# A change to a kernel

A Trainium2 kernel in raw Bass for eight cores. Each change is traced through the code before it is run; then its result is given, and at the end why.

## The inputs

The reference program's inputs, by name, type and shape, before any split over the cores:

~~~text
L0_attn_x: float32 [8, 2048, 1024]
L0_attn_time_decay: float32 [64]
L0_attn_time_first: float32 [64]
L0_attn_key_w: float32 [64, 1024]
L0_attn_value_w: float32 [64, 1024]
L0_attn_output_w: float32 [1024, 64]
L0_attn_time_shift_gates: float32 [1024]
L0_attn_ln_w: float32 [1024]
L0_attn_ln_b: float32 [1024]
L0_ffn_W1: float32 [4096, 1024]
L0_ffn_b1: float32 [4096]
L0_ffn_W2: float32 [1024, 4096]
L0_ffn_b2: float32 [1024]
L1_attn_W_x: float32 [2048, 1024]
L1_attn_b_x: float32 [2048]
L1_attn_W_dt: float32 [1024, 1024]
L1_attn_b_dt: float32 [1024]
L1_attn_A_log: float32 [1024]
L1_ffn_weight: float32 [1024, 1024]
~~~

## The kernel

This version passes the check below. Parts that the changes do not touch are left out, as marked.

~~~python
import contextlib
import numpy as np
import ml_dtypes
import concourse.bass as bass
import concourse.mybir as mybir
from concourse.bass_utils import run_bass_kernel_spmd
F32 = mybir.dt.float32
BF16 = mybir.dt.bfloat16
FP8 = mybir.dt.float8e4
I32 = mybir.dt.int32
Alu = mybir.AluOpType
Act = mybir.ActivationFunctionType
# ... lines 13 to 20 left out
B, S, D, N, FF = 8, 2048, 1024, 64, 4096
DC = D // 128
J = FF // 128
G = 4
GW = S // G
TT = GW // 128
class Chain:
    def __init__(self, sem):
        self.sem, self.n = sem, 0
    def __call__(self, ins):
        ins.then_inc(self.sem, 1)
        self.n += 1
        return self.n
def build_core():
    nc = bass.Bass("TRN2", target_bir_lowering=False)
    ins, outs = {}, {}
    def I(name, shape, dt=F32):
        ins[name] = nc.dram_tensor(name, shape, dt, kind="ExternalInput").ap()
        return ins[name]
    x_in = I("x", [S, D])
    xT = I("xT", [D, S])
    w1p = I("w1p", [128, J * 1024])
    w2p = I("w2p", [128, J * 1024])
    l1p = I("l1p", [128, 32 * 1024])
    kvt = I("kvt", [128, 2 * DC * N])
    owt = I("owt", [N, D])
# ... lines 47 to 52 left out
    outs["outT"] = nc.dram_tensor("outT", [D, S], F32, kind="ExternalOutput").ap()
    outT = outs["outT"]
    with contextlib.ExitStack() as EX:
        E = EX.enter_context
        fence = E(nc.sbuf_tensor("fence", [128, 212800], mybir.dt.uint8))
        BASE = 16512
        ZU = 1024
        XB = ZU + 32 * 4096
        Y = XB + 4 * 8192
        YT = Y + 8192
        YX = YT + 9 * 2048
        CB = YX + 3 * 2048 + 2 * 2048 + 2048 + 4096 + 2048
        HOLE = ZU + 31 * 4096 + 3072
        def at(name, off, shape, dt):
            return nc.alloc_sbuf_tensor_at(name, shape, dt, offset=BASE + off)
        w1all = at("w1f", ZU, [128, J * 1024], F32)
        w1f = [w1all[:, 1024 * p:1024 * (p + 1)] for p in range(J)]
        w1q = [at("w1q%d" % p, ZU + 4096 * p - 1024, [128, 1024], FP8) for p in range(J)]
        hq = [at("hq%d" % p, ZU + 4096 * p, [128, GW], BF16) for p in range(J)]
# ... lines 72 to 79 stand in the diff
        x1n = (at("x1n0", YT, [128, D], F32), at("x1n1", YT + 4 * 2048, [128, D], F32))
        xn1t = at("xn1tok", YT + 2 * 2048, [128, D], BF16)
        qt = at("qtok", YT + 3 * 2048, [128, D], BF16)
        xr = [at("xring%d" % k, YX + 2048 * k, [128, GW], F32) for k in range(3)]
        sg = [at("sgate%d" % k, YX + 3 * 2048 + 2048 * k, [128, GW], F32) for k in range(2)]
# ... lines 85 to 91 stand in the diff
        xtok = [at("xtok%d" % k, YX + 2048 * k, [128, D], BF16) for k in range(2)]
        xs = [at("xs%d" % k, YX + 4096 + 1024 * k, [128, GW], BF16) for k in range(2)]
        mixt = [at("mixt%d" % k, YX + 6144 + 2048 * k, [128, GW], F32) for k in range(2)]
        sqx = [at("sqx%d" % k, YX + 10240 + 1024 * k, [128, GW], BF16) for k in range(2)]
        kvs = at("kvs", YX + 12288, [128, 2 * DC * N], F32)
        AT = {n: at("at_" + n, YT + 2048 * i, [N, GW], F32) for i, n in
              enumerate(("msq", "rs", "kr", "vr", "kv", "st"))}
        o = CB
        identb = at("identb", o, [128, 128], BF16)
# ... lines 101 to 106 left out
        absc = at("absc", o + 2176, [128, 80], F32)
        bst = at("bst", o + 2496, [128, 48], F32)
        mv = at("mv", o + 2688, [128, 8], F32)
        rs4 = at("rs4", o + 2720, [128, 8], F32)
# ... lines 111 to 114 left out
        b2v, b1v = vp[:, 32:40], vp[:, 40:72]
        tdv, tfv = vp[0:N, 72:73], vp[0:N, 73:74]
        bdt, bx = vp[:, 74:82], vp[:, 82:98]
        gsig, gsig1m, aneg, atmp = sm[:, 0:8], sm[:, 8:16], sm[:, 16:24], sm[:, 24:32]
# ... lines 119 to 126 left out
        ps = E(nc.psum_tensor("ps", [128, 4096], F32))
        def bank(b):
            return ps[:, 512 * b:512 * (b + 1)]
        def pair(b):
            return ps[:, 512 * b:512 * (b + 2)]
# ... lines 132 to 146 stand in the diff
        s_sum, s_scm, s_scd = sem("wsum"), sem("scale_mm"), sem("scale_ready")
        s_tw1, s_td1, s_tw, s_td = sem("w1_int"), sem("w1_tern"), sem("w_int"), sem("w_tern")
        s_f1, s_gelu, s_f2, s_silu = sem("ffn1_mm"), sem("gelu"), sem("ffn2_mm"), sem("ep_silu")
        s_o, s_t, s_x1, s_cast = sem("o_mm"), sem("ep_mul"), sem("ep_add"), sem("x1_bf")
        s_t1s, s_bn2, s_rs2, s_nm2 = sem("ln2_tr_stat"), sem("ln2_stat"), sem("ln2_rstd"), sem("ln2_nmr")
        s_t1, s_n1, s_n2, s_amx = sem("ln2_tr"), sem("ln2_norm"), sem("ln2_norm_bf"), sem("ln2_amax")
        s_q1, s_q2, s_dg, s_rho = sem("q_round"), sem("q_bf"), sem("rho_diag"), sem("rho_mm")
        s_t2, s_t3, s_e2, s_e3, s_rrow = sem("xn1_tr"), sem("q_tr"), sem("xn1_evac"), sem("q_evac"), sem("rho_row")
        s_l1 = sem("l1_mm")
        s_z, s_bt, s_ct, s_E, s_dA = sem("z_out"), sem("b_out"), sem("c_out"), sem("e_held"), sem("dta")
        s_cc = sem("c_min")
        s_ez, s_ln, s_alp, s_tanh, s_gate = sem("exp_z"), sem("dt_made"), sem("alpha"), sem("tanh_c"), sem("gate")
        s_v, s_h, s_abv, s_abh, s_y = sem("v_made"), sem("h_scan"), sem("abs_v"), sem("abs_h"), sem("y_made")
        s_c = sem("dve_chain")
# ... lines 161 to 171 stand in the diff
            c, w = b // 4, b % 4
            return 48 + (c, 8 + c, 16 + c, 24 + c)[w]
        def act_abs(i):
# ... lines 175 to 202 stand in the diff
                        e.wait_ge(s_td, q - 32 + 1)
                    elif q < 96:
                        if act_abs(q - 64):
                            e.wait_ge(s_absa, n_abs(q - 64, True))
# ... lines 207 to 209 left out
                        e.wait_ge(s_td, q - 64 + 1)
                i = r % 32
                src = (w2p if r < 64 else l1p)[:, i * 1024:(i + 1) * 1024]
                e.dma_start(out=stg[k][:], in_=src).then_inc(s_S[k], 16)
# ... lines 214 to 219 stand in the diff
                    m = e.matmul(ps[0:N, 128 + h:129 + h], kvs[:, h * 512 + c * N:h * 512 + (c + 1) * N], lnb[:, c:c + 1],
                                 start=(c == 0), stop=(c == DC - 1))
            m.then_inc(s_su, 1)
            e.wait_ge(s_d0, 1)
            for h in range(2):
                for c in range(DC):
# ... lines 226 to 246 stand in the diff
                    st, sp = c == 0, c == DC - 1
                    n = a * DC + c
                    e.wait_ge(s_xs, n + 1)
                    e.matmul(bank(kb)[0:N, :], kvp[:, c * N:(c + 1) * N], xs[n % 2][:], start=st, stop=sp)
                    e.matmul(bank(kb + 1)[0:N, :], kvp[:, 512 + c * N:512 + (c + 1) * N], xs[n % 2][:], start=st, stop=sp)
                    e.matmul(bank(kb + 2)[0:N, :], oned[:], xs[n % 2][:], start=st, stop=sp)
                    e.matmul(bank(kb + 3)[0:N, :], oned[:], sqx[n % 2][:], start=st, stop=sp)._wait_ge(s_sq, n + 1).then_inc(s_kvm, 1)
            def scale(b, n, k):
                e.matmul(ps[:, 512 * b:512 * b + 1], onesf[:], wsum[n], start=True, stop=True)._wait_ge(s_sum, k + 1).then_inc(s_scm, 1)
            scale(3, "w1", 0)
            def ffn1(g, p):
# ... lines 258 to 265 left out
                m.then_inc(s_f1, 1)
            def ffn2(g, c):
                b = 4 + c % 2
                if c >= 2:
                    e.wait_ge(s_silu, g * DC + c - 1)
                else:
                    e.wait_ge(s_gelu, (g + 1) * J)
                for j in range(J):
                    m = e.matmul(bank(b), w2q[j][:, c * 128:(c + 1) * 128], hq[j][:], start=(j == 0), stop=(j == J - 1))
                m.then_inc(s_f2, 1)
            def omm(g, c, b):
                i = g * DC + c
                e.wait_ge(s_silu, i + 1)
                if c >= 2 and g:
                    e.wait_ge(s_t, i - 1)
                e.matmul(bank(b), owb[:, c * 128:(c + 1) * 128], states[:, g * GW:(g + 1) * GW], start=True, stop=True).then_inc(s_o, 1)
# ... lines 282 to 299 left out
            def tr_stat(g, tt):
# ... lines 301 to 303 left out
                if tt == 0:
                    e.wait_ge(s_cast, (g + 1) * DC)
                    e.wait_ge(s_t, (g + 1) * DC)
# ... lines 307 to 319 left out
            def tr_back(g, tt, q):
                if q:
                    e.wait_ge(s_e2, 4 * g + tt + 1)
                elif tt:
                    e.wait_ge(s_e3, 4 * g + tt)
                src = qt if q else xn1t
                e.wait_ge(s_q2 if q else s_n2, 4 * g + tt + 1)
                for c in range(DC):
                    m = e.matmul(ps[:, 3072 + 128 * c:3072 + 128 * (c + 1)], src[:, c * 128:(c + 1) * 128], identb[:],
                                 start=True, stop=True)
                m.then_inc(s_t3 if q else s_t2, 1)
                if q:
                    e.matmul(ps[:, 1536 + 128 * tt:1536 + 128 * (tt + 1)], onesf[:], diag[:], start=True, stop=True)._wait_ge(
                        s_dg, 4 * g + tt + 1).then_inc(s_rho, 1)
            def ln2_at(g, p):
                if 4 <= p < 8:
# ... lines 336 to 345 stand in the diff
            scale(3, "w2", 1)
            e.wait_ge(s_scd, 2)
            for j in range(J):
                e.wait_ge(s_td, j + 1)
                if j == 0:
                    e.wait_ge(s_gelu, J)
                for c in range(DC):
                    m = e.matmul(bank(c), w2q[j][:, c * 128:(c + 1) * 128], hq[j][:], start=(j == 0), stop=(j == J - 1))
                    if j == J - 1:
# ... lines 355 to 361 stand in the diff
                    ln2_at(g - 1, p)
                    if g == 1 and p < 3:
                        e.wait_ge(s_t, p + 1)
                    if g == 3 and p == 0:
                        e.wait_ge(s_xback, 16)
# ... lines 367 to 372 stand in the diff
                        scale(4, WN[k], k)
                        e.wait_ge(s_scd, k + 1)
                e.wait_ge(s_e3, 4 * g)
                e.wait_ge(s_rrow, g)
                e.wait_ge(s_gelu, (g + 1) * J)
                for c in range(DC):
                    if c >= 2:
                        omm(g, c - 2, 6 + c % 2)
# ... lines 381 to 383 left out
                omm(g, 7, 7)
            for p in range(J):
                ln2_at(G - 1, p)
            e.wait_ge(s_e3, 4 * G)
            e.wait_ge(s_rrow, G)
            for c in range(DC):
                l1(G - 1, c)
        @blk.vector
        def _(e):
            e.memset(c_eps, 1e-5)
# ... lines 394 to 399 stand in the diff
            n = dv(e.tensor_scalar(netf, etf, -1.0, None, Alu.mult)._wait_ge(s_a0, 6))
            e.tensor_copy(bvv, ps[0:N, 129:130])._wait_ge(s_su, 1)
            e.wait_ge(s_c, n)
            e.tensor_mul(ekb, netf, ps[0:N, 128:129])
            for c in range(DC):
                for h in range(2):
# ... lines 406 to 412 stand in the diff
                for h in range(2):
# ... lines 414 to 456 stand in the diff
                    s_mt, n + 1).then_inc(s_xs, 1)
            def post(a, st):
                kb = 4 * (a % 2)
                if st == 0:
# ... lines 461 to 463 left out
                    e.tensor_sub(AT["rs"][:], bank(kb + 3)[0:N, :], AT["msq"][:])._wait_ge(s_am, 4 * a + 1).then_inc(s_dp, 1)
                elif st == 1:
                    if a:
                        e.wait_ge(s_dp, 4 * a - 1)
                    e.tensor_mul(AT["kr"][:], bank(kb)[0:N, :], AT["rs"][:])._wait_ge(s_am, 4 * a + 3).then_inc(s_dp, 1)
                    n = dv(e.tensor_mul(AT["vr"][:], bank(kb + 1)[0:N, :], AT["rs"][:]))
                    return n
                elif st == 2:
                    e.wait_ge(s_c, dv.n)
                    e.scalar_tensor_tensor(AT["kv"][:], AT["vr"][:], bvv, AT["kr"][:], Alu.add, Alu.mult)._wait_ge(
                        s_am, 4 * a + 4).then_inc(s_dp, 1)
                    if a:
                        e.wait_ge(s_stb, a)
                        n = dv(e.tensor_copy(stc, AT["st"][:, GW - 1:GW]))
# ... lines 478 to 488 stand in the diff
            def scale(n, k, src, numel, eps, op1):
                m = dv(e.tensor_reduce(wsum[n], src, AxX, Alu.add))
                e.wait_ge(s_c, m)
                e.nop().then_inc(s_sum, 1)
                return lambda b: scale2(n, k, b, numel, eps, op1)
            def scale2(n, k, b, numel, eps, op1):
                m = dv(e.tensor_scalar(wscl[n], ps[:, 512 * b:512 * b + 1], 1.0 / numel, eps, Alu.mult, op1)._wait_ge(s_scm, k + 1))
                e.reciprocal(wrec[n], wscl[n])._wait_ge(s_c, m).then_inc(s_scd, 1)
# ... lines 497 to 503 left out
            def clip(T):
                r = 32 + T if T < 32 else 64 + T
                dst = w2q[T] if T < 32 else l1q[T - 32]
                e.tensor_scalar(dst[:], stg[s_slot(r)].bitcast(I32)[:], 1.0, -1.0, Alu.min, Alu.max, saturate=False)._wait_ge(
                    s_tw, T + 1).then_inc(s_td, 1)
            def absw(col, r, s):
                e.tensor_reduce(absc[:, col:col + 1], stg[s_slot(r)][:], AxX, Alu.add, apply_absolute_value=True)._wait_ge(
                    s_S[s_slot(r)], s_cnt(r)).then_inc(s, 1)
            for p in range(J):
                clip1(p)
                if p in (1, 3, 5):
                    post(G - 1, (p - 1) // 2)
                absw(16 + p, p, s_abs2)
            e.wait_ge(s_abs2, 32)
            scale("w2", 1, absc[:, 16:48], D * FF, 1e-8, Alu.max)(3)
            for T in range(32):
# ... lines 520 to 530 stand in the diff
                if k:
                    e.wait_ge(s_alp, k)
                e.wait_ge(s_rrow, g + 1)
                e.scalar_tensor_tensor(L["z"][:], bank(0), wscl["dt"], rrow[:], Alu.mult, Alu.mult)._wait_ge(s_l1, 4 * k + 1).then_inc(s_z, 1)
                e.scalar_tensor_tensor(L["bu"][:], bank(1), wscl["x"], rrow[:], Alu.mult, Alu.mult)._wait_ge(s_l1, 4 * k + 2).then_inc(s_bt, 1)
                n = dv(e.tensor_scalar(L["bu"][:], L["bu"][:], bx[:, c:c + 1], 5.0, Alu.add, Alu.min)._wait_ge(s_bt, k + 1))
                if k >= 2:
                    e.wait_ge(s_acc[k % 2], 16 * (k // 2))
                e.scalar_tensor_tensor(cb[:], bank(2), wscl["x"], rrow[:], Alu.mult, Alu.mult)._wait_ge(s_l1, 4 * k + 3).then_inc(s_ct, 1)
                e.tensor_scalar(cb[:], cb[:], bx[:, 8 + c:9 + c], 5.0, Alu.add, Alu.min)._wait_ge(s_ct, k + 1).then_inc(s_cc, 1)
                e.tensor_scalar(L["z"][:], L["z"][:], E_LO, E_HI, Alu.max, Alu.min)._wait_ge(s_ez, k + 1).then_inc(s_E, 1)
                return n
            def l1_rec_a(g, c, n):
                k = g * DC + c
                e.tensor_scalar(L["al"][:], L["z"][:], aneg[:, c:c + 1], -10.0, Alu.mult, Alu.max)._wait_ge(s_ln, k + 1).then_inc(s_dA, 1)
                e.wait_ge(s_c, n)
                return dv(e.scalar_tensor_tensor(L["bu"][:], L["bu"][:], -5.0, L["z"][:], Alu.max, Alu.mult))
            def l1_rec_b(g, c, n):
                k = g * DC + c
                e.wait_ge(s_c, n)
                e.tensor_mul(L["v"][:], L["al"][:], L["bu"][:])._wait_ge(s_alp, k + 1).then_inc(s_v, 1)
                if k:
                    e.wait_ge(s_y, k)
                e.tensor_tensor_scan(L["h"][:], L["al"][:], L["v"][:], hcar[:, c:c + 1] if g else 0.0, Alu.mult, Alu.add)._wait_ge(
# ... lines 555 to 557 left out
            def l1_tail(g, c, n):
# ... lines 559 to 561 left out
                m = dv(e.scalar_tensor_tensor(L["ha"][:], L["ha"][:], P_MIN, L["v"][:], Alu.max, Alu.max)._wait_ge(s_abh, k + 1))
                e.wait_ge(s_c, m)
                m = dv(e.tensor_tensor_scan(L["ha"][:], L["al"][:], L["ha"][:], mcar[:, c:c + 1] if g else 1.0, Alu.mult, Alu.is_ge))
# ... lines 565 to 568 left out
                m2 = dv(e.scalar_tensor_tensor(cb[:], cb[:], -T5, L["h"][:], Alu.max, Alu.mult)._wait_ge(s_tanh, k + 1))
                e.wait_ge(s_c, m2)
                m2 = dv(e.tensor_mul(cb[:], cb[:], L["ha"][:]))
                if g < G - 1:
                    e.tensor_copy(mcar[:, c:c + 1], L["ha"][:, GW - 1:GW])
                e.wait_ge(s_c, m2)
                e.tensor_mul(cb[:], cb[:], L["gt"][:])._wait_ge(s_gate, k + 1).then_inc(s_y, 1)
            def stat2(g, tt):
                b = 4 + 2 * (tt % 2)
                e.bn_stats(bst[:, 12 * tt:12 * tt + 6], bank(b))._wait_ge(s_t1s, 4 * g + tt + 1)
# ... lines 579 to 581 left out
                e.bn_aggr(mv[:, 2 * tt:2 * tt + 2], bst[:, 12 * tt:12 * tt + 12])._wait_ge(s_c, n).then_inc(s_bn2, 1)
# ... lines 583 to 588 left out
            def amax2(g, tt):
# ... lines 590 to 592 left out
                n = dv(e.tensor_reduce(amx[:, 4 * tt:4 * tt + 1], x1n[tt % 2][:], AxX, Alu.max, apply_absolute_value=True)._wait_ge(s_n1, i + 1))
                n = dv(e.tensor_scalar(amx[:, 4 * tt:4 * tt + 1], amx[:, 4 * tt:4 * tt + 1], 1e-5, None, Alu.max)._wait_ge(s_c, n))
                n = dv(e.reciprocal(amx[:, 4 * tt + 1:4 * tt + 2], amx[:, 4 * tt:4 * tt + 1])._wait_ge(s_c, n))
# ... lines 596 to 600 left out
            def quant2(g, tt):
# ... lines 602 to 604 left out
                e.tensor_scalar(qt[:], x1n[tt % 2][:], M23, None, Alu.subtract)._wait_ge(s_q1, i + 1).then_inc(s_q2, 1)
# ... lines 606 to 621 left out
            for g in range(1, G + 1):
# ... lines 623 to 633 left out
                if g == 1:
                    e.wait_ge(s_absa, 8)
# ... lines 636 to 659 left out
        def _(e):
            e.wait_ge(s_const, 80)
            e.activation(gsig, tsg, Act.Sigmoid).then_inc(s_a0, 1)
            e.activation(atmp, alog, Act.Abs).then_inc(s_a0, 1)
            e.activation(atmp, atmp, Act.Exp, scale=-1.0)._wait_ge(s_a0, 2).then_inc(s_a0, 1)
            e.activation(atmp, atmp, Act.Ln, bias=1.0)._wait_ge(s_a0, 3).then_inc(s_a0, 1)
            e.activation(wv, tdv, Act.Exp).then_inc(s_a0, 1)
            e.activation(etf, tfv, Act.Exp).then_inc(s_a0, 1)
            def abs1(i):
                if i == 0:
                    e.wait_ge(s_ow, 1)
# ... lines 671 to 683 stand in the diff
                e.wait_ge(s_nm, q + 1)
                for u in range(2):
# ... lines 686 to 697 stand in the diff
                    if a:
                        e.wait_ge(s_dp, 4 * a - 3)
                    e.activation(AT["msq"][:], bank(kb + 2)[0:N, :], Act.Square)._wait_ge(s_kvm, DC * (a + 1)).then_inc(s_am, 1)
                elif st == 1:
                    e.activation(AT["rs"][:], AT["rs"][:], Act.Ln, bias=c_eps[0:N, :])._wait_ge(s_dp, 4 * a + 1).then_inc(s_am, 1)
                    e.activation(AT["rs"][:], AT["rs"][:], Act.Exp, scale=-0.5)._wait_ge(s_am, 4 * a + 2).then_inc(s_am, 1)
                elif st == 2:
# ... lines 705 to 711 stand in the diff
                    post(a - 1, c // 2)
# ... lines 713 to 719 stand in the diff
                abs1(i1)
                i1 += 1
            post(G - 1, 0)
            def tern1(p):
                e.activation(w1f[p].bitcast(I32), w1f[p], Act.Copy, scale=wrec["w1"]).then_inc(s_tw1, 1)
            def tern(T):
                r = 32 + T if T < 32 else 64 + T
                k = s_slot(r)
                nm = "w2" if T < 32 else l1_kind(T - 32)
                e.activation(stg[k].bitcast(I32)[:], stg[k][:], Act.Copy, scale=wrec[nm])._wait_ge(s_S[k], s_cnt(r)).then_inc(s_tw, 1)
            def gelu(g, p):
                q = g * J + p
                if g and p == 0:
                    e.wait_ge(s_f2, g * DC)
                e.activation(hq[p][:], bank(p % 3), Act.Gelu, bias=b1v[:, p:p + 1])._wait_ge(s_f1, q + 1).then_inc(s_gelu, 1)
# ... lines 735 to 737 left out
            for p in range(J):
                if p + 2 < J:
                    tern1(p + 2)
                if p in (1, 3, 5):
                    post(G - 1, (p + 1) // 2)
                gelu(0, p)
            e.wait_ge(s_scd, 2)
            for T in range(32):
# ... lines 746 to 757 stand in the diff
                    e.wait_ge(s_absa, n_abs(i, True) - 1)
                e.activation(qt[:], stg[s_slot(r)][:], Act.Abs, accum_out=absc[:, l1_col(i):l1_col(i) + 1])._wait_ge(
                    s_S[s_slot(r)], s_cnt(r)).then_inc(s_absa, 1)
            def rstd2(g):
                e.wait_ge(s_bn2, 4 * g + 4)
                vv = mv.rearrange("p (k two) -> p k two", two=2)
                e.activation(rs4[:, 0:4], vv[:, :, 1], Act.Ln, bias=c_eps).then_inc(s_rs2, 1)
                e.activation(rs4[:, 0:4], rs4[:, 0:4], Act.Exp, scale=-0.5)._wait_ge(s_rs2, 2 * g + 1).then_inc(s_rs2, 1)
            def norm2(g, tt):
                i = 4 * g + tt
                if tt == 0:
                    e.wait_ge(s_nm2, g + 1)
                    if g:
                        e.wait_ge(s_y, g * DC)
                    e.wait_ge(s_rs2, 2 * g + 2)
                if i >= 2:
                    e.wait_ge(s_q2, i - 1)
                e.activation(x1n[tt % 2][:], pair(4), Act.Identity, scale=rs4[:, tt:tt + 1], bias=rs4[:, 4 + tt:5 + tt])._wait_ge(
                    s_t1, i + 1).then_inc(s_n1, 1)
                if i:
                    e.wait_ge(s_t2, i)
                e.activation(xn1t[:], pair(4), Act.Identity, scale=rs4[:, tt:tt + 1], bias=rs4[:, 4 + tt:5 + tt]).then_inc(s_n2, 1)
            def qround(g, tt):
                i = 4 * g + tt
                e.activation(x1n[tt % 2][:], x1n[tt % 2][:], Act.Identity, scale=amx[:, 4 * tt + 1:4 * tt + 2], bias=c_m23)._wait_ge(
                    s_amx, i + 1).then_inc(s_q1, 1)
            def back(g, tt, q):
                i = 4 * g + tt
                dst = X[QS[g]] if q else X[g]
                if q and tt == 0 and g == 0:
                    e.wait_ge(s_spill, 16)
                e.activation(dst[:, :, tt * 128:(tt + 1) * 128], pair(6).rearrange("p (c t) -> p c t", t=128), Act.Copy)._wait_ge(
                    s_t3 if q else s_t2, i + 1).then_inc(s_e3 if q else s_e2, 1)
                if q and tt == TT - 1:
                    e.activation(rrow[:], bank(3), Act.Copy)._wait_ge(s_rho, i + 1).then_inc(s_rrow, 1)
            def ln2_at(g, p):
                if p == 8:
                    rstd2(g)
                if p >= 9 and (p - 9) % 4 == 0 and (p - 9) // 4 < TT:
                    norm2(g, (p - 9) // 4)
                if p >= 11 and (p - 11) % 4 == 0 and (p - 11) // 4 < TT:
                    qround(g, (p - 11) // 4)
                if p >= 12 and (p - 12) % 4 == 0 and (p - 12) // 4 < TT:
                    back(g, (p - 12) // 4, False)
                if p >= 15 and (p - 15) % 4 == 0 and (p - 15) // 4 < TT:
# ... lines 803 to 809 left out
            for g in range(1, G + 1):
                for p in range(J):
# ... lines 812 to 815 left out
                    if g > 1 and p == 3:
                        cast(g - 1, 7)
                    if g < G:
                        gelu(g, p)
                    if g == 1 and act_abs(p):
                        absa(p)
                    ln2_at(g - 1, p)
                if g == 1:
                    for k in range(2, 5):
                        e.wait_ge(s_scd, k + 1)
                    for b in range(4):
                        tern(32 + b)
                for s in range(DC):
                    k = (g - 1) * DC + s
                    e.activation(L["z"][:], L["z"][:], Act.Exp, bias=bdt[:, s:s + 1])._wait_ge(s_z, k + 1).then_inc(s_ez, 1)
# ... lines 831 to 833 left out
                    e.activation(L["z"][:], L["z"][:], Act.Ln, bias=1.0)._wait_ge(s_E, k + 1).then_inc(s_ln, 1)
                    e.activation(L["al"][:], L["al"][:], Act.Exp)._wait_ge(s_dA, k + 1).then_inc(s_alp, 1)
# ... lines 836 to 840 left out
                    e.activation(cbuf[k % 2][:], cbuf[k % 2][:], Act.Tanh)._wait_ge(s_cc, k + 1).then_inc(s_tanh, 1)
                    if k:
                        e.wait_ge(s_y, k)
                    e.activation(L["gt"][:], bank(3), Act.Silu, scale=wscl["f"])._wait_ge(s_l1, 4 * k + 4).then_inc(s_gate, 1)
                    e.activation(L["ha"][:], L["h"][:], Act.Abs)._wait_ge(s_h, k + 1).then_inc(s_abh, 1)
                    e.activation(L["v"][:], L["v"][:], Act.Abs).then_inc(s_abv, 1)
                    if g < G and s >= 3:
                        cast(g, s - 3)
                if g < G:
# ... lines 850 to 881 stand in the diff
                        add((g - 1) * DC + s - 1)
                    if g < G and s >= 2:
                        xstore(g * DC + s - 2)
                    if g < G and s >= 3:
                        xload(g * DC + s)
                if g == 1:
                    e.wait_ge(s_l1, 4 * DC)
                    e.dma_start(out=X[3][:], in_=xnsp).then_inc(s_xback, 16)
                add((g - 1) * DC + 7)
                if g < G:
                    xstore(g * DC + 6)
                    xstore(g * DC + 7)
                    for i in range(3):
# ... lines 895 to 902 stand in the diff
    def A(n):
        return np.asarray(inputs[n], f32)
    def blocks(w):
        o, i = w.shape
# ... lines 907 to 910 left out
    common = dict(
        w1p=np.ascontiguousarray(blocks(A("L0_ffn_W1")).reshape(128, -1)),
        w2p=np.ascontiguousarray(A("L0_ffn_W2").T.reshape(J, 128, D).transpose(1, 0, 2).reshape(128, -1)),
        l1p=np.ascontiguousarray(l1.reshape(128, -1)),
        kvt=np.ascontiguousarray(np.concatenate(kv, axis=1)),
        owt=np.ascontiguousarray(A("L0_attn_output_w").T),
# ... lines 917 to 940 left out
~~~

## The check

Each version is built for the chip and then run in the instruction-level simulator with its race detector on. The run must end, and the outputs must be finite and agree with the reference within bounds. A version can fail by a data race, a semaphore race, a deadlock, NaN or inf, wrong values, a read of memory that it has not written, or a refusal by the build. The simulator fills memory that was never written with NaN and refuses most reads of bytes that still belong to an earlier tile.

## Change 1, to the kernel above

~~~diff
--- before.py
+++ after.py
@@ -72,8 +72,8 @@
         w2q = [at("w2q%d" % p, ZU + 4096 * p + 1024, [128, 1024], FP8) for p in range(J)]
         l1q = [at("l1q%d" % p, ZU + 4096 * p + 2048, [128, 1024], FP8) for p in range(32)]
         X = [at("xslot%d" % g, XB + 8192 * g, [128, DC, GW], BF16) for g in range(G)]
-        SOFF = (Y, Y + 4096, YT + 6 * 2048)
-        stg = [at("stage%d" % k, SOFF[k], [128, 1024], F32) for k in range(3)]
+        SOFF = (Y, Y + 4096, YT + 6 * 2048, XB, XB + 4096)
+        stg = [at("stage%d" % k, SOFF[k], [128, 1024], F32) for k in range(5)]
         L = {n: at("l1_" + n, YT + 2048 * i, [128, GW], F32) for i, n in
              enumerate(("z", "bu", "v", "c0", "h", "ha", "al", "gt", "c1"))}
         cbuf = (L["c0"], L["c1"])
@@ -85,7 +85,7 @@
         rrow = at("rhorow", YX + 5 * 2048, [128, GW], F32)
         states = at("states", YX + 6 * 2048, [N, S], BF16)
         owb = at("owb", YX + 8 * 2048, [N, D], BF16)
-        xt = [at("xtile%d" % k, Y + 4096 * k, [128, D], F32) for k in range(5)]
+        xt = [at("xtile%d" % t, ZU + 4096 * (21 + t) if t < 11 else Y + 4096 * (t - 11), [128, D], F32) for t in range(16)]
         owf = at("owf", YT + 6 * 2048, [N, D], F32)
         dump = at("absdump", YT + 6 * 2048, [128, 2048], BF16)
         kvp = at("kvp", YT + 8 * 2048, [128, 2 * DC * N], BF16)
@@ -132,15 +132,15 @@
         def sem(name):
             return E(nc.semaphore(name))
         s_const, s_kvin, s_owin = sem("const_in"), sem("kv_in"), sem("ow_in")
-        s_xin = [sem("x_in%d" % k) for k in range(5)]
+        s_xin = [sem("x_in%d" % t) for t in range(16)]
         s_w1in = [sem("w1_in%d" % k) for k in range(8)]
-        s_S = [sem("stage_in%d" % k) for k in range(3)]
+        s_S = [sem("stage_in%d" % k) for k in range(5)]
         s_spill, s_xback = sem("xn_spilled"), sem("xn_back")
-        s_xr, s_xst = [sem("xr_in%d" % k) for k in range(3)], [sem("x1_out%d" % k) for k in range(3)]
+        s_xr, s_xst = [sem("xr_in%d" % k) for k in range(8)], [sem("x1_out%d" % k) for k in range(8)]
         s_acc = [sem("y_added%d" % k) for k in range(2)]
         s_a0, s_d0, s_su, s_ow = sem("act_setup"), sem("dve_setup"), sem("setup_mm"), sem("ow_cast")
         s_bn, s_rs, s_nm, s_xt = sem("ln1_stat"), sem("ln1_rstd"), sem("ln1_nmr"), sem("ln1_norm")
-        s_tp, s_ev = sem("ln1_tr"), sem("ln1_evac")
+        s_tp, s_ev, s_eva = sem("ln1_tr"), sem("ln1_evac_dve"), sem("ln1_evac_act")
         s_mt, s_xs, s_sq, s_kvm = sem("mix_half"), sem("mix_made"), sem("mix_sq"), sem("kv_mm")
         s_am, s_dp, s_stb = sem("attn_act"), sem("attn_dve"), sem("states_bf")
         s_ab1, s_abs2, s_absa, s_absd = sem("abs_w1"), sem("abs_w2"), sem("abs_l1_act"), sem("abs_l1_dve")
@@ -161,11 +161,13 @@
         dv = Chain(s_c)
         blk = E(nc.Block())
         def s_slot(r):
+            if 32 <= r < 64:
+                return (r - 32) % 5
             return r % 3 if r < 96 else r % 2
         def s_cnt(r):
             return 16 * len([q for q in range(r + 1) if s_slot(q) == s_slot(r)])
         def s_prev(r):
-            return max([q for q in range(r) if s_slot(q) == s_slot(r)])
+            return max([q for q in range(r) if s_slot(q) == s_slot(r)], default=-1)
         def l1_kind(b):
             return ("dt", "x", "x", "f")[b % 4]
         def l1_col(b):
@@ -175,28 +177,40 @@
             return i % 4 == 3
         def n_abs(i, act):
             return len([q for q in range(i + 1) if act_abs(q) == act])
+        def xk(i):
+            return i if i < 8 else (i - 8) % 3
+        def xrb(i):
+            return xr[xk(i)] if xk(i) < 3 else L[("z", "bu", "v", "c0", "h")[i - 3]]
+        def xr_cnt(i):
+            return 16 * len([q for q in range(i + 1) if xk(q) == xk(i)])
+        def sgb(i):
+            return (sg[0], sg[1], L["ha"], L["c1"])[i % 4] if i < 8 else sg[i % 2]
         QS = (3, 0, 1, 2)
         @blk.sync
         def _(e):
             for dst, src in ((identb, c_identb), (identf, c_ident), (onesf, c_ones), (oned, c_oned)):
                 e.dma_start(out=dst[:], in_=src).then_inc(s_const, 16)
             e.dma_start(out=vp[:, 0:98], in_=vpk).then_inc(s_const, 16)
-            e.dma_start(out=xt[0][:], in_=x_in[0:128, :]).then_inc(s_xin[0], 16)
-            e.dma_start(out=kvs[:], in_=kvt).then_inc(s_kvin, 16)
-            e.dma_start(out=owf[:], in_=owt).then_inc(s_owin, 16)
-            for t in range(1, 16):
-                if t >= 5:
-                    e.wait_ge(s_xt, t - 4)
-                e.dma_start(out=xt[t % 5][:], in_=x_in[t * 128:(t + 1) * 128, :]).then_inc(s_xin[t % 5], 16)
+            for t in range(16):
+                e.dma_start(out=xt[t][:], in_=x_in[t * 128:(t + 1) * 128, :]).then_inc(s_xin[t], 16)
+                if t == 7:
+                    e.dma_start(out=kvs[:], in_=kvt).then_inc(s_kvin, 16)
+                    e.dma_start(out=owf[:], in_=owt).then_inc(s_owin, 16)
+            for i in range(8):
+                if i >= 5:
+                    e.wait_ge(s_xt, 4 * i - 17)
+                e.dma_start(out=w1all[:, 4096 * i:4096 * (i + 1)], in_=w1p[:, i * 4096:(i + 1) * 4096]).then_inc(s_w1in[i], 16)
             for r in range(128):
                 k = s_slot(r)
-                if r < 3:
+                q = s_prev(r)
+                if q < 0:
                     if k == 2:
                         e.wait_ge(s_ab1, 16)
+                    elif k < 2:
+                        e.wait_ge(s_xt, 16)
                     else:
-                        e.wait_ge(s_xt, 16)
+                        e.wait_ge(s_f1, J)
                 else:
-                    q = s_prev(r)
                     if q < 32:
                         e.wait_ge(s_abs2, q + 1)
                     elif q < 64:
@@ -214,6 +228,18 @@
         @blk.tensor
         def _(e):
             e.wait_ge(s_const, 80)
+            for t in range(16):
+                if t >= 2:
+                    if t % 2 == 0:
+                        e.wait_ge(s_ev, t // 2)
+                    else:
+                        e.wait_ge(s_eva, t // 2)
+                e.wait_ge(s_xt, t + 1)
+                b = 4 + 2 * (t % 2)
+                for c in range(DC):
+                    m = e.matmul(ps[:, 512 * b + 128 * c:512 * b + 128 * (c + 1)], xtok[t % 2][:, c * 128:(c + 1) * 128], identb[:],
+                                 start=True, stop=True)
+                m.then_inc(s_tp, 1)
             e.wait_ge(s_kvin, 16)
             for h in range(2):
                 for c in range(DC):
@@ -226,21 +252,13 @@
                     m = e.matmul(ps[:, h * N:(h + 1) * N], onesf[:], kvs[:, h * 512 + c * N:h * 512 + (c + 1) * N],
                                  start=(c == 0), stop=(c == DC - 1))
             m.then_inc(s_su, 1)
-            for t in range(16):
-                if t >= 2:
-                    e.wait_ge(s_ev, t - 1)
-                e.wait_ge(s_xt, t + 1)
-                b = 4 + 2 * (t % 2)
-                for c in range(DC):
-                    m = e.matmul(ps[:, 512 * b + 128 * c:512 * b + 128 * (c + 1)], xtok[t % 2][:, c * 128:(c + 1) * 128], identb[:],
-                                 start=True, stop=True)
-                m.then_inc(s_tp, 1)
             for a in range(G):
                 kb = 4 * (a % 2)
                 if a >= 2:
                     e.wait_ge(s_dp, 4 * (a - 1))
                 elif a == 1:
-                    e.wait_ge(s_ev, 16)
+                    e.wait_ge(s_ev, 8)
+                    e.wait_ge(s_eva, 8)
                 else:
                     e.wait_ge(s_d0, 2)
                 for c in range(DC):
@@ -336,10 +354,10 @@
                     tr_stat(g, p - 4)
                 if p >= 10 and (p - 10) % 4 == 0 and (p - 10) // 4 < TT:
                     tr_norm(g, (p - 10) // 4)
-                if p >= 12 and (p - 12) % 4 == 0 and (p - 12) // 4 < TT:
-                    tr_back(g, (p - 12) // 4, False)
-                if p >= 15 and (p - 15) % 4 == 0 and (p - 15) // 4 < TT:
-                    tr_back(g, (p - 15) // 4, True)
+                if p >= 13 and (p - 13) % 4 == 0 and (p - 13) // 4 < TT:
+                    tr_back(g, (p - 13) // 4, False)
+                if p >= 16 and p % 4 == 0 and (p - 16) // 4 < TT:
+                    tr_back(g, (p - 16) // 4, True)
             e.wait_ge(s_scd, 1)
             for p in range(J):
                 ffn1(0, p)
@@ -355,7 +373,7 @@
                         m.then_inc(s_f2, 1)
             e.wait_ge(s_stb, G)
             e.wait_ge(s_ow, 1)
-            for c in range(DC):
+            for c in range(4):
                 omm(0, c, c)
             for g in range(1, G):
                 for p in range(J):
@@ -367,6 +385,9 @@
                     if g > 1 and p == 0:
                         e.wait_ge(s_gate, (g - 1) * DC)
                     ffn1(g, p)
+                    if g == 1 and p < 2:
+                        omm(0, 4 + 2 * p, 4 + 2 * p)
+                        omm(0, 5 + 2 * p, 5 + 2 * p)
                 if g == 1:
                     e.wait_ge(s_n2, 4)
                     for k in range(2, 5):
@@ -394,6 +415,33 @@
             e.memset(c_m23, M23)
             e.memset(zero, 0.0)
             e.wait_ge(s_const, 80)
+            def evac(t):
+                b = 4 + 2 * (t % 2)
+                g, tt = t // TT, t % TT
+                e.tensor_copy(X[g][:, :, tt * 128:(tt + 1) * 128], pair(b).rearrange("p (c t) -> p c t", t=128))._wait_ge(
+                    s_tp, t + 1).then_inc(s_ev, 1)
+            for q in range(8):
+                for u in range(2):
+                    t = 2 * q + u
+                    k = t % 4
+                    if t >= 4:
+                        e.wait_ge(s_bn, t - 3)
+                    e.bn_stats(bst[:, 12 * k:12 * k + 6], xt[t][:, 0:512])._wait_ge(s_xin[t], 16)
+                    n = dv(e.bn_stats(bst[:, 12 * k + 6:12 * k + 12], xt[t][:, 512:1024]))
+                    if t >= 4:
+                        e.wait_ge(s_xt, t - 3)
+                    e.bn_aggr(mv[:, 2 * k:2 * k + 2], bst[:, 12 * k:12 * k + 12])._wait_ge(s_c, n).then_inc(s_bn, 1)
+                kk = 2 * (q % 2)
+                e.wait_ge(s_bn, 2 * q + 2)
+                for u in range(2):
+                    m = e.scalar_tensor_tensor(rs4[:, 4 + kk + u:5 + kk + u], mv[:, 2 * (kk + u):2 * (kk + u) + 1], -1.0,
+                                               rs4[:, kk + u:kk + u + 1], Alu.mult, Alu.mult)._wait_ge(s_rs, 2 * q + 2)
+                m.then_inc(s_nm, 1)
+                if q:
+                    evac(2 * q - 2)
+                if q == 4:
+                    e.tensor_copy(owb[:], owf[:])._wait_ge(s_owin, 16).then_inc(s_ow, 1)
+            evac(14)
             e.tensor_scalar(gsig1m, gsig, 1.0, -1.0, Alu.subtract, Alu.mult)._wait_ge(s_a0, 1)
             n = dv(e.scalar_tensor_tensor(aneg, alog, 0.0, atmp, Alu.max, Alu.add)._wait_ge(s_a0, 4))
             e.tensor_scalar(aneg, aneg, -1.0, None, Alu.mult)._wait_ge(s_c, n)
@@ -406,7 +454,6 @@
                     m = e.tensor_scalar(kvs[:, h * 512 + c * N:h * 512 + (c + 1) * N], kvs[:, h * 512 + c * N:h * 512 + (c + 1) * N],
                                         lnw[:, c:c + 1], None, Alu.mult)
             m.then_inc(s_d0, 1)
-            e.tensor_copy(owb[:], owf[:])._wait_ge(s_owin, 16).then_inc(s_ow, 1)
             e.wait_ge(s_su, 2)
             e.wait_ge(s_d0, 1)
             for c in range(DC):
@@ -414,43 +461,11 @@
                     m = e.scalar_tensor_tensor(kvp[:, h * 512 + c * N:h * 512 + (c + 1) * N], ps[:, h * N:(h + 1) * N], -1.0 / D,
                                                kvs[:, h * 512 + c * N:h * 512 + (c + 1) * N], Alu.mult, Alu.add)
             m.then_inc(s_d0, 1)
-            def evac(t):
-                b = 4 + 2 * (t % 2)
-                g, tt = t // TT, t % TT
-                e.tensor_copy(X[g][:, :, tt * 128:(tt + 1) * 128], pair(b).rearrange("p (c t) -> p c t", t=128))._wait_ge(
-                    s_tp, t + 1).then_inc(s_ev, 1)
-            for q in range(8):
-                for u in range(2):
-                    t = 2 * q + u
-                    k = t % 4
-                    if t >= 4:
-                        e.wait_ge(s_bn, t - 3)
-                    e.bn_stats(bst[:, 12 * k:12 * k + 6], xt[t % 5][:, 0:512])._wait_ge(s_xin[t % 5], 16 * (t // 5 + 1))
-                    n = dv(e.bn_stats(bst[:, 12 * k + 6:12 * k + 12], xt[t % 5][:, 512:1024]))
-                    if t >= 4:
-                        e.wait_ge(s_xt, t - 3)
-                    e.bn_aggr(mv[:, 2 * k:2 * k + 2], bst[:, 12 * k:12 * k + 12])._wait_ge(s_c, n).then_inc(s_bn, 1)
-                if q:
-                    evac(2 * q - 2)
-                kk = 2 * (q % 2)
-                e.wait_ge(s_bn, 2 * q + 2)
-                for u in range(2):
-                    m = e.scalar_tensor_tensor(rs4[:, 4 + kk + u:5 + kk + u], mv[:, 2 * (kk + u):2 * (kk + u) + 1], -1.0,
-                                               rs4[:, kk + u:kk + u + 1], Alu.mult, Alu.mult)._wait_ge(s_rs, 2 * q + 2)
-                m.then_inc(s_nm, 1)
-                if q:
-                    evac(2 * q - 1)
-            evac(14)
-            evac(15)
-            def mix_a(n):
+            def mix_b(n):
                 a, c = n // DC, n % DC
                 if n == 0:
-                    e.wait_ge(s_ev, 16)
-                if n >= 2:
-                    e.wait_ge(s_xs, n - 1)
-                e.tensor_scalar(mixt[n % 2][:], X[(a + 2) % G][:, c, :], gsig[:, c:c + 1], None, Alu.mult).then_inc(s_mt, 1)
-            def mix_b(n):
-                a, c = n // DC, n % DC
+                    e.wait_ge(s_ev, 8)
+                    e.wait_ge(s_eva, 8)
                 if n >= 2:
                     e.wait_ge(s_kvm, n - 1)
                 e.scalar_tensor_tensor(xs[n % 2][:], X[a][:, c, :], gsig1m[:, c:c + 1], mixt[n % 2][:], Alu.mult, Alu.add)._wait_ge(
@@ -478,11 +493,8 @@
                         e.wait_ge(s_c, n)
                     e.tensor_tensor_scan(AT["st"][:], wv.broadcast_to([N, GW]), AT["kv"][:], stc if a else 0.0, Alu.mult, Alu.add)._wait_ge(
                         s_dp, 4 * a + 3).then_inc(s_dp, 1)
-            mix_a(0)
             for n in range(32):
                 a, c = n // DC, n % DC
-                if n + 1 < 32:
-                    mix_a(n + 1)
                 mix_b(n)
                 if a and c in (1, 3, 5):
                     post(a - 1, (c - 1) // 2)
@@ -520,11 +532,10 @@
                 clip(T)
             def ep(g, c, b):
                 i = g * DC + c
-                k = i % 3
                 e.wait_ge(s_o, i + 1)
-                e.tensor_mul(sg[i % 2][:], bank(b), sg[i % 2][:])._wait_ge(s_silu, i + 1).then_inc(s_t, 1)
-                e.wait_ge(s_xr[k], 16 * (i // 3 + 1))
-                e.tensor_add(xr[k][:], sg[i % 2][:], xr[k][:])._wait_ge(s_t, i + 1).then_inc(s_x1, 1)
+                e.tensor_mul(sgb(i)[:], bank(b), sgb(i)[:])._wait_ge(s_silu, i + 1).then_inc(s_t, 1)
+                e.wait_ge(s_xr[xk(i)], xr_cnt(i))
+                e.tensor_add(xrb(i)[:], sgb(i)[:], xrb(i)[:])._wait_ge(s_t, i + 1).then_inc(s_x1, 1)
             def l1_evac(g, c):
                 k = g * DC + c
                 cb = cbuf[k % 2]
@@ -671,13 +682,14 @@
                 else:
                     e.wait_ge(s_ab1, i)
                 e.activation(dump[:], w1all[:, 2048 * i:2048 * (i + 1)], Act.Abs, accum_out=absc[:, i:i + 1])._wait_ge(s_w1in[i // 2], 16).then_inc(s_ab1, 1)
-            def w1dma(i):
-                e.dma_start(out=w1all[:, 4096 * i:4096 * (i + 1)], in_=w1p[:, i * 4096:(i + 1) * 4096]).then_inc(s_w1in[i], 16)
+            def evac(t):
+                b = 4 + 2 * (t % 2)
+                g, tt = t // TT, t % TT
+                e.activation(X[g][:, :, tt * 128:(tt + 1) * 128], pair(b).rearrange("p (c t) -> p c t", t=128), Act.Copy)._wait_ge(
+                    s_tp, t + 1).then_inc(s_eva, 1)
             for q in range(8):
                 kk = 2 * (q % 2)
                 e.wait_ge(s_bn, 2 * q + 2)
-                if q >= 2:
-                    e.wait_ge(s_xt, 2 * q - 2)
                 vv = mv.rearrange("p (k two) -> p k two", two=2)
                 e.activation(rs4[:, kk:kk + 2], vv[:, kk:kk + 2, 1], Act.Ln, bias=c_eps).then_inc(s_rs, 1)
                 e.activation(rs4[:, kk:kk + 2], rs4[:, kk:kk + 2], Act.Exp, scale=-0.5)._wait_ge(s_rs, 2 * q + 1).then_inc(s_rs, 1)
@@ -686,12 +698,14 @@
                     t = 2 * q + u
                     if t >= 2:
                         e.wait_ge(s_tp, t - 1)
-                    e.activation(xtok[t % 2][:], xt[t % 5][:], Act.Identity, scale=rs4[:, kk + u:kk + u + 1],
+                    e.activation(xtok[t % 2][:], xt[t][:], Act.Identity, scale=rs4[:, kk + u:kk + u + 1],
                                  bias=rs4[:, 4 + kk + u:5 + kk + u])._wait_ge(s_rs, 2 * q + 2).then_inc(s_xt, 1)
-                w1dma(q)
-                if q >= 6:
-                    abs1(2 * (q - 6))
-                    abs1(2 * (q - 6) + 1)
+                if q:
+                    evac(2 * q - 1)
+                if q >= 5:
+                    abs1(2 * (q - 5))
+                    abs1(2 * (q - 5) + 1)
+            evac(15)
             def post(a, st):
                 kb = 4 * (a % 2)
                 if st == 0:
@@ -705,7 +719,7 @@
                     e.activation(AT["kr"][:], AT["kr"][:], Act.Exp, scale=netf, bias=ekb)._wait_ge(s_dp, 4 * a + 2).then_inc(s_am, 1)
                 else:
                     e.activation(states[:, a * GW:(a + 1) * GW], AT["st"][:], Act.Copy)._wait_ge(s_dp, 4 * a + 4).then_inc(s_stb, 1)
-            i1 = 4
+            i1 = 6
             for n in range(32):
                 a, c = n // DC, n % DC
                 if a and c in (0, 2, 4, 6):
@@ -713,7 +727,7 @@
                 if n >= 2:
                     e.wait_ge(s_kvm, n - 1)
                 e.activation(sqx[n % 2][:], xs[n % 2][:], Act.Square)._wait_ge(s_xs, n + 1).then_inc(s_sq, 1)
-                if n % 5 in (1, 3) and i1 < 16:
+                if n % 3 == 1 and i1 < 16:
                     abs1(i1)
                     i1 += 1
             while i1 < 16:
@@ -746,12 +760,14 @@
                 tern(T)
             def silu(g, c, b):
                 i = g * DC + c
-                if i >= 2:
+                if i >= 8:
                     e.wait_ge(s_x1, i - 1)
-                e.activation(sg[i % 2][:], bank(b), Act.Silu, bias=b2v[:, c:c + 1])._wait_ge(s_f2, i + 1).then_inc(s_silu, 1)
+                elif i >= 4:
+                    e.wait_ge(s_x1, i - 3)
+                e.activation(sgb(i)[:], bank(b), Act.Silu, bias=b2v[:, c:c + 1])._wait_ge(s_f2, i + 1).then_inc(s_silu, 1)
             def cast(g, c):
                 i = g * DC + c
-                e.activation(X[g][:, c, :], xr[i % 3][:], Act.Copy)._wait_ge(s_x1, i + 1).then_inc(s_cast, 1)
+                e.activation(X[g][:, c, :], xrb(i)[:], Act.Copy)._wait_ge(s_x1, i + 1).then_inc(s_cast, 1)
             def absa(i):
                 r = 64 + i
                 if i > 3:
@@ -850,32 +866,43 @@
                     silu(g, 7, 5)
         @blk.gpsimd
         def _(e):
+            def mix_a(n):
+                a, c = n // DC, n % DC
+                if n >= 2:
+                    e.wait_ge(s_xs, n - 1)
+                e.tensor_scalar(mixt[n % 2][:], X[(a + 2) % G][:, c, :], gsig[:, c:c + 1], None, Alu.mult).then_inc(s_mt, 1)
             def xload(i):
                 if i >= G * DC:
                     return
-                g, c, k = i // DC, i % DC, i % 3
-                if i >= 3:
-                    e.wait_ge(s_cast, i - 2)
-                    e.wait_ge(s_xst[k], 16 * (i // 3))
-                e.dma_start(out=xr[k][:], in_=xT[c * 128:(c + 1) * 128, g * GW:(g + 1) * GW]).then_inc(s_xr[k], 16)
+                g, c = i // DC, i % DC
+                if i >= 8:
+                    q = max(q for q in range(i) if xk(q) == xk(i))
+                    e.wait_ge(s_cast, q + 1)
+                    e.wait_ge(s_xst[xk(i)], xr_cnt(q))
+                e.dma_start(out=xrb(i)[:], in_=xT[c * 128:(c + 1) * 128, g * GW:(g + 1) * GW]).then_inc(s_xr[xk(i)], 16)
             def xstore(i):
-                g, c, k = i // DC, i % DC, i % 3
-                e.dma_start(out=outT[c * 128:(c + 1) * 128, g * GW:(g + 1) * GW], in_=xr[k][:])._wait_ge(s_x1, i + 1).then_inc(s_xst[k], 16)
+                g, c = i // DC, i % DC
+                e.dma_start(out=outT[c * 128:(c + 1) * 128, g * GW:(g + 1) * GW], in_=xrb(i)[:])._wait_ge(s_x1, i + 1).then_inc(s_xst[xk(i)], 16)
             def add(k):
                 g, c = k // DC, k % DC
-                e.wait_ge(s_xst[k % 3], 16 * (k // 3 + 1))
+                e.wait_ge(s_xst[xk(k)], xr_cnt(k))
                 e.dma_start(out=outT[c * 128:(c + 1) * 128, g * GW:(g + 1) * GW], in_=cbuf[k % 2][:], accum_op=Alu.add)._wait_ge(
                     s_y, k + 1).then_inc(s_acc[k % 2], 16)
-            e.wait_ge(s_ev, 16)
+            e.wait_ge(s_a0, 1)
+            e.wait_ge(s_ev, 8)
+            e.wait_ge(s_eva, 8)
+            for n in range(32):
+                mix_a(n)
             e.wait_ge(s_xs, 32)
             e.dma_start(out=xnsp, in_=X[3][:]).then_inc(s_spill, 16)
             e.wait_ge(s_kvm, 32)
             e.wait_ge(s_stb, G)
-            for i in range(3):
+            for i in range(8):
                 xload(i)
             for i in range(DC):
                 xstore(i)
-                xload(i + 3)
+            for i in range(8, 11):
+                xload(i)
             for g in range(1, G + 1):
                 for s in range(DC):
                     if s >= 1:
@@ -895,8 +922,8 @@
                         xload((g + 1) * DC + i)
             for k in range(2):
                 e.wait_ge(s_acc[k], 16 * 16)
-            for k in range(3):
-                e.wait_ge(s_xst[k], 16 * len([i for i in range(32) if i % 3 == k]))
+            for k in range(8):
+                e.wait_ge(s_xst[k], 16 * len([i for i in range(32) if xk(i) == k]))
     return nc, ins, outs
 def _host_layout(inputs):
     f32 = np.float32
~~~

### Trace

1. Hunks in order.
- SOFF/stg: five stage slots; slots 3 and 4 lie at XB and XB+4096, on X[0].
- xt: sixteen tiles; t<11 on w1 blocks 21..31, t=11..15 at Y.
- Semaphores: s_xin 16, s_S 5, s_xr and s_xst 8, new s_eva.
- s_slot and s_prev: modulo 5 for r=32..63, default -1.
- New xk, xrb, xr_cnt, sgb: group 0's xr tiles 3..7 are L z, bu, v, c0, h; its gates also use ha and c1.
- sync: x loads unthrottled, w1 loads moved here, stage waits changed.
- tensor: transposes before the setup matmuls; tr_back at p=13 and 16; omm(0,4..7) after ffn1(1,0) and ffn1(1,1).
- vector: LN1 moved up, even evacs only, mix_a gone; ep uses xrb/sgb.
- scalar: odd evacs, w1dma gone, abs1 earlier, silu and cast on the new buffers.
- gpsimd: mix_a, xload/xstore/add on the new slots, eight first loads.

2. Addresses: XB=132096, Y=164864, YT=173056, YX=191488. The total is unchanged. xt[11..15] covers Y..YT+12288, and owf starts at YT+12288.

3. Can a w1 load hit a live xt? `e.wait_ge(s_xt, 4 * i - 17)`: i=5 writes blocks 20..23 (t=0,1,2) after s_xt 3; i=6 writes 24..27 (t=3..6) after 7; i=7 writes 28..31 (t=7..10) after 11. i=0..4 stop at block 19. Norm t follows s_nm, which follows the bn_stats reads, so both readers are covered.

4. LN1 handshakes. The scalar wait `s_xt, 2 * q - 2` is gone. For q=2, vector's bn_aggr of t=5 waits s_xt 2 and then raises s_bn to 6, which scalar awaits; rs4 is still protected.
 Transposes: t=2 waits s_ev 1 (evac 0), t=3 waits s_eva 1 (evac 1), t=15 waits s_eva 7 (evac 13). At q=1 vector does nmr, then evac(0) on s_tp 1; scalar norms 2 and 3 need s_tp 1 and 2, and evac(1) needs 2. At q=7 norm 15 needs s_tp 14, and tr 13 needs s_eva 6 from q=6. No cycle.
 abs1(0) at q=5 awaits s_ow, which vector raises at q=4. abs1 count: 6 in the loop and n=1,4,..,28 gives 10, total 16.

5. mix_a on gpsimd: SBUF operands only, gsig after s_a0 1, X after s_ev 8 and s_eva 8. Slot reuse has `e.wait_ge(s_xs, n - 1)`, and mix_b waits s_mt n+1. The loop closes.

6. Stage slots on X[0]. r=35 and r=36 have q=-1 and wait s_f1 32, so every ffn1(0,·) read of X[0] is done; mix reads precede through s_xs. r=40 has q=35 and waits s_td 4. r=64 is slot 1, q=63, s_td 32; r=65 is slot 2, q=59; r=66 is slot 0, q=62. Counts follow s_cnt. cast(0,·) writes X[0] only after s_x1, which follows s_o, and omm follows s_td 32 on PE. Closed.

7. Split omm and shifted tr_back. silu(0,7) waits s_x1 4, and omm(0,0..3) are issued before the group loop, so that is met. omm(0,6) and omm(0,7) follow ffn1(1,1); tr_stat(0,0) still waits s_t 8. Scalar's back at p=12 meets PE's tr_back before ffn1(13); scalar's at 15 meets PE's at 16. Four trips each: 13,17,21,25 and 16,20,24,28. No cycle appears in the printed lines.

8. Do xrb(3..7) and sgb(2), sgb(3) start on free memory? z..ha are AT's six tiles; gpsimd loads after `e.wait_ge(s_stb, G)`, behind the last scan and copy. c1 is kvp, whose matmuls precede ffn2 on PE. Entry is ordered.

9. Exit is the other side. Same bytes have later owners: x1n0 at YT..YT+4096 is z and bu (tiles 3 and 4); xn1t at YT+4096 is v (5); qt at YT+6144 is c0 (6); x1n1 at YT+8192 is h and ha (tile 7, gate).
 Readers of tiles 3..7 are vector's add, scalar's cast and the gpsimd DMA `e.dma_start(out=outT[...], in_=xrb(i)[:])._wait_ge(s_x1, i + 1).then_inc(s_xst[xk(i)], 16)`. Does anyone wait for s_xst[3..7] before the new owner writes?
 Printed waits on s_xst are in xload (i>=8 has xk 0..2 only), in add(k), and at the kernel's end. All are on gpsimd. add(3) comes only after y of group 0, far later than LN2 of group 0.

10. The new owners. norm2(0,0) at g=1, p=9 executes `e.activation(x1n[tt % 2][:], ...)` after s_nm2 1, s_rs2 2 and s_t1 1. Back through PE these reach s_cast 8 and s_t 8, thus the cast and the vector reads, never the store's completion. So x1n0 is written with the DMA reads of tiles 3 and 4 unordered; xn1t likewise against tile 5.

11. An earlier owner: absa. act_abs is `i % 4 == 3`, so at g=1, p=3 scalar runs `e.activation(qt[:], stg[s_slot(r)][:], Act.Abs, ...)` with r=67, awaiting s_S[1] and no earlier absa (i > 3 is false). qt is tile 6's c0. omm(0,6) is issued after ffn1(1,1), so ep(0,6) and xstore(6) fall about when absa(3) runs. The s_S wait leads to sync and to vector's absolute sums, not to s_xst. Where scalar casts group 0's tile 6 is left out, so its order against absa cannot be settled; the store remains unordered either way.

12. Could something imply completion? xstore's increment is the only signal that its read has ended; the Trainium skill's DMA page makes the full completion semaphore the ordering available to the author. In group 0 no gpsimd output after xstore(3..7) passes through a wait on s_xst[3..7] and then feeds scalar before norm2: xload(8) waits only s_xst[0]. Parts of the scalar, PE and vector code between are left out, but they are unchanged, and the former xr tiles did not overlap x1n or qt, so no printed need for such a wait existed there.

13. Weighing: LN1, w1, the stage ring and mix_a close on their waits. What remains is a missing order between the x1 store DMAs from tiles 3..7 and scalar's writes of qt, x1n and xn1t. It holds on every schedule as an absent ordering, and wrong output values would need the DMA to lose in time. The forecast is a data race, first at absa(3) or at norm2(0,0).

Verdict before the run: it fails with a data race (chance of passing: 8 in 100).

### Result

The version failed with a data race.

~~~text
RaceCondition: Single-core race (core 0)
WRITE(qtok_193) without proper synchronization with prior op READ(l1_c0_184) that updates x1_out6 to 16, but this WRITE only waited on x1_out6 >= 0. The prior op is SDMA packets on SWDGE queue 0 (qPoolDynamic) engines 0,1,2,3,4,5,6,7,8,9,10,11,12,13,14,15 (#15 on engine 0).
Prior Instruction I-7823 :  PL DMACopy wait:S[ep_add]>=7 out=[dt.float32@outT_set+1572864:[[2048, 128], [1, 512]]] in=[dt.float32@l1_c0_184_set:[[512, 128], [1, 512]]] queue=qPoolDynamic mode=Copy oob_is_err=True cce_op=AluOpType.bypass single_packet=False ant_dge_precooked=False  update:S[x1_out6]+=16
Current Instruction I-7130 : ACT Activation wait:S[stage_in1]>=320 out=[dt.bfloat16@qtok_193_set:[[1024, 128], [1, 1024]], dt.float32@absc_243_set+72:[[80, 128], [1, 1]]] in=[dt.float32@stage1_177_set:[[1024, 128], [1, 1024]], 0, 1, 0] func=ActivationFunctionType.Abs  update:S[abs_l1_act]++1
~~~

## Trying a fix

Steps 9 to 12 found this. The unwaited prior read is `xstore(6)`, raising `x1_out6` to 16; the current write is `absa(3)`, waiting for `stage_in1` 320 (r=67). A repair supplies `s_xst[6]` there, and `s_xst` 3, 4, 5 and 7 before `norm2(0,0)` takes the other tiles' bytes.

~~~diff
--- before.py
+++ after.py
@@ -771,4 +771,6 @@
             def absa(i):
                 r = 64 + i
+                if i == 3:
+                    e.wait_ge(s_xst[6], 16)
                 if i > 3:
                     e.wait_ge(s_absa, n_abs(i, True) - 1)
@@ -786,4 +788,7 @@
                     if g:
                         e.wait_ge(s_y, g * DC)
+                    else:
+                        for k in (3, 4, 5, 7):
+                            e.wait_ge(s_xst[k], 16)
                     e.wait_ge(s_rs2, 2 * g + 2)
                 if i >= 2:
~~~

Each of these five semaphores gains 16 once, so the full count proves its store has read the tile. Later vector writes of the same bytes follow scalar's. The new risk is a deadlock: `absa(3)` now needs `xstore(6)`, behind `ep(0,6)`, but `omm(0,6)` needs no later scalar work and the stores precede `xload(8)`. The place of `ep(0,6)` on vector is left out. A fault hidden in the later LN2 steps or groups is the larger risk. Chance of passing: 82 in 100.

The patched version failed with a data race.

~~~text
RaceCondition: Single-core race (core 0)
WRITE(qtok_193) without proper synchronization with prior op READ(qtok_193) which is PE instruction #995, but this WRITE is only synchronized with PE instructions through #994.
Prior Instruction I-1740 :  PE Matmult out=[dt.float32@ps_set+3072:[[4096, 128], [1, 128]]] in=[dt.bfloat16@identb_236_set:[[128, 128], [1, 128]], dt.bfloat16@qtok_193_set:[[1024, 128], [1, 128]]] start_tensor_calc=True stop_tensor_calc=True tile_size=(128, 128) tile_position=(0, 0) 
Current Instruction I-7165 : ACT Activation wait:S[stage_in1]>=384 out=[dt.bfloat16@qtok_193_set:[[1024, 128], [1, 1024]], dt.float32@absc_243_set+75:[[80, 128], [1, 1]]] in=[dt.float32@stage1_177_set:[[1024, 128], [1, 1024]], 0, 1, 0] func=ActivationFunctionType.Abs  update:S[abs_l1_act]++1
~~~

### A second try, on top of the first

The store race is gone, and a second fault that it hid now shows. The write adds to `absc+75`, which is `l1_col(15)`, so it is `absa(15)`, using `qt` as its dump at g=1, p=15. The prior read is matmul 995, reading the first 128 columns of `qt` in `tr_back(0,0,True)`. At p=15 that transpose stood before `ffn1(1,15)`, so `gelu(1,15)` ordered it before `absa(15)`. The change moved it to p=16, which `gelu(1,15)` does not reach; the dump could also replace the quantized values before they are read. `absa(19)`, `absa(23)` and `absa(27)` face the transposes at 20, 24 and 28. A repair can make each wait for its transpose. A wait on `s_t3` in `absa` supplies that and keeps the move; placing `absa` after `qround` would meet the next `quant2`.

~~~diff
--- before.py
+++ after.py
@@ -773,4 +773,6 @@
                 if i == 3:
                     e.wait_ge(s_xst[6], 16)
+                if 15 <= i < 31:
+                    e.wait_ge(s_t3, (i - 11) // 4)
                 if i > 3:
                     e.wait_ge(s_absa, n_abs(i, True) - 1)
~~~

For i = 15, 19, 23 and 27 the counts are 1 to 4, and `absa(31)` already follows the transpose at 28. The next `quant2` needs a `qround` that scalar issues after `absa`, so the dump ends first. The transpose at 16 needs scalar only through `back` at 12 and a `quant2` that the old order had finished before `absa(15)`, so no cycle appears. Orders in left-out vector lines and later groups are the remaining risk. Chance of passing: 82 in 100.

The patched version passed the check.

The run confirms that the five `s_xst` waits and the `s_t3` waits together end both reported races with no deadlock; the patched version was not run on a chip. No run tested the `norm2` waits alone. By the addresses tile 7's wait is needed there. Those for tiles 3, 4 and 5 add nothing after `absa(3)` has waited for `s_xst[6]`: their stores were issued earlier on the same queue, over the same 16 engines, and in each ring a later write, the semaphore's included, comes after the earlier reads. The patch cures both faults and keeps the moved transposes. Scalar now waits for the store of tile 6, and later for four transposes. No further printed place needs mending.

## Why change 1 failed

Two rules decide the case. A DMA's read of its source is known to have ended when its full semaphore count has arrived, as the Trainium skill's DMA page has it. The full count of a later DMA over the same rings shows it too; here scalar waited for neither. Before the change the x1 tiles were the three `xring` tiles at YX, apart from `qt`, `x1n` and `xn1t`, so scalar needed no wait on `s_xst`.

The second rule concerns scratch. An output that nobody reads is still a write, and must be ordered after every earlier read of the bytes' real contents. No wait in `absa` named the transposes of `qt`. They were covered only by their place: at p=15, 19, 23 and 27 PE issued `tr_back` before `ffn1(1,p)`, and `gelu(1,p)` waits `s_f1` before `absa(p)`. Moving them by one step removed that cover.

A chip could be harmed by either: scalar's scratch could enter `outT` through the store, or replace the quantized values before they are transposed. That is not run.

The trace in hindsight. Step 11 decided the first fault: it names the write and the store that the first message reports. The result settles that nothing unseen orders `absa(3)` behind the store; it does not settle where tile 6 is cast. One slip: step 12's "xload(8) waits only s_xst[0]" omits `e.wait_ge(s_cast, q + 1)`, which is `s_cast` >= 1 there; the conclusion stands, as neither signal covers tiles 3..7. Step 12 also calls a store's own increment the only signal that its read has ended, which is too strict: the full count of a later DMA over the same rings shows it as well. No such count was awaited by scalar before these writes.

The trace missed the second fault. Step 7 compared the moved transposes with scalar's `back` and looked for a cycle, but not with `absa` at p=15, 19, 23 and 27, and step 13 took the stores to be all that remained. The `norm2` overlaps of steps 9 and 10 were reported in no run; the patched version waits for `s_xst` 3, 4, 5 and 7 there.

To carry over. When a change moves DMA-source tiles onto bytes that other tiles share, list every later writer of those bytes, scratch outputs included, and find what orders it after the DMA's read, such as a wait, direct or through other engines, on that DMA's full count or on that of a later DMA over the same rings. When it moves a read to a later step, check also which writers were ordered behind it only by its old place.
